# Ordering rework in a hand-synchronised two-layer graph attention kernel: score buffer reuse, PSUM ring waits, V replication semaphores and the residual staging slots

A Trainium2 kernel in raw Bass, reviewed for correctness before it was run.

## The reference

~~~python
import numpy as np
import jax
import jax.numpy as jnp
def _softmax(x, axis=-1):
    return jax.nn.softmax(x, axis=axis)
def _gelu(x):
    return jax.nn.gelu(x, approximate=True)
def _silu(x):
    return jax.nn.silu(x)
def _sigmoid(x):
    return jax.nn.sigmoid(x)
def _layernorm(x, axis=-1, eps=1e-05):
    m = jnp.mean(x, axis=axis, keepdims=True)
    v = jnp.var(x, axis=axis, keepdims=True)
    return (x - m) / jnp.sqrt(v + eps)
def _scatter_add(tgt, idx, src, axis=0):
    return tgt.at[idx].add(src)
def _segment_sum(src, seg, n):
    return jax.ops.segment_sum(src, seg, n)
kernel_name = 'mk_adj_preln_d2_adj_r2_afdf91'
def setup_inputs(seed: int=0):
    np.random.seed(seed)
    _w = jnp.asarray
    def _rec_inputs():
        import jax
        import jax.numpy as jnp
        _gk = jax.random.key(seed)
        x = -0.0001538 + 1 * jax.random.normal(jax.random.fold_in(_gk, 1), (16, 512, 384), jnp.float32)
        _w = (1.0 + jnp.arange(512, dtype=jnp.float32)) ** (-0.5)
        _w = _w / _w.mean()
        _pij = jnp.clip(0.015625 * _w[:, None] * _w[None, :], 0.0, 1.0)
        _a = jax.random.uniform(jax.random.fold_in(_gk, 2), (16, 512, 512)) < _pij
        _af = _a.astype(jnp.float32)
        _af = _af * jax.random.uniform(jax.random.fold_in(_gk, 3), (16, 512, 512), jnp.float32, 0.05, 0.999992)
        adj = _af
        return (x, adj)
    x, adj = _rec_inputs()
    def _L0_gnn_setup():
        import jax, jax.numpy as jnp
        import numpy as np
        B, N, D, H = (8, 512, 384, 12)
        HD = D // H
        def _split_heads(x):
            b, n, _ = x.shape
            return x.reshape(b, n, H, HD).transpose(0, 2, 1, 3)
        key = jax.random.key(seed)
        ks = jax.random.split(key, 10)
        input_graph = jax.random.normal(ks[0], (B, N, D), dtype=jnp.float32)
        u = jax.random.uniform(ks[1], (B, N, N), dtype=jnp.float32)
        keep = jax.random.uniform(ks[2], (B, N, N)) < 0.15
        adj = jnp.where(keep, u, 0.0)
        s = 1.0 / np.sqrt(D)
        Wq = jax.random.normal(ks[3], (D, D), dtype=jnp.float32) * s
        bq = jnp.zeros((D,), dtype=jnp.float32)
        Wk = jax.random.normal(ks[4], (D, D), dtype=jnp.float32) * s
        bk = jnp.zeros((D,), dtype=jnp.float32)
        Wv = jax.random.normal(ks[5], (D, D), dtype=jnp.float32) * s
        bv = jnp.zeros((D,), dtype=jnp.float32)
        beta = jnp.asarray(0.1, dtype=jnp.float32)
        return {'input_graph': input_graph, 'adj': adj, 'Wq': Wq, 'bq': bq, 'Wk': Wk, 'bk': bk, 'Wv': Wv, 'bv': bv, 'beta': beta}
    _L0_gnn_all = _L0_gnn_setup()
    _L0_gnn_in = {k: v for k, v in _L0_gnn_all.items() if k in ('Wq', 'bq', 'Wk', 'bk', 'Wv', 'bv', 'beta')}
    del _L0_gnn_all
    def _L1_gnn_setup():
        import jax, jax.numpy as jnp
        import numpy as np
        NUM_HEADS = 12
        HIDDEN = 384
        HEAD = HIDDEN // NUM_HEADS
        B, N = (16, 256)
        key = jax.random.key(seed)
        ks = jax.random.split(key, 9)
        s = 0.02
        return {'x': jax.random.normal(ks[0], (B, N, HIDDEN), jnp.float32), 'spatial_encoding': jax.random.normal(ks[1], (B, N, N), jnp.float32), 'edge_encoding': jax.random.normal(ks[2], (B, N, N), jnp.float32), 'Wq': jax.random.normal(ks[3], (HIDDEN, HIDDEN), jnp.float32) * s, 'Wk': jax.random.normal(ks[4], (HIDDEN, HIDDEN), jnp.float32) * s, 'Wv': jax.random.normal(ks[5], (HIDDEN, HIDDEN), jnp.float32) * s, 'bv': jax.random.normal(ks[6], (HIDDEN,), jnp.float32) * s, 'Wo': jax.random.normal(ks[7], (HIDDEN, HIDDEN), jnp.float32) * s, 'bo': jax.random.normal(ks[8], (HIDDEN,), jnp.float32) * s}
    _L1_gnn_all = _L1_gnn_setup()
    _L1_gnn_in = {k: v for k, v in _L1_gnn_all.items() if k in ('Wq', 'Wk', 'Wv', 'bv', 'Wo', 'bo')}
    del _L1_gnn_all
    return {'x': x, 'adj': adj, 'L0_gnn_Wq': _L0_gnn_in['Wq'], 'L0_gnn_bq': _L0_gnn_in['bq'], 'L0_gnn_Wk': _L0_gnn_in['Wk'], 'L0_gnn_bk': _L0_gnn_in['bk'], 'L0_gnn_Wv': _L0_gnn_in['Wv'], 'L0_gnn_bv': _L0_gnn_in['bv'], 'L0_gnn_beta': _L0_gnn_in['beta'], 'L1_gnn_Wq': _L1_gnn_in['Wq'], 'L1_gnn_Wk': _L1_gnn_in['Wk'], 'L1_gnn_Wv': _L1_gnn_in['Wv'], 'L1_gnn_bv': _L1_gnn_in['bv'], 'L1_gnn_Wo': _L1_gnn_in['Wo'], 'L1_gnn_bo': _L1_gnn_in['bo']}
def reference(x, adj, L0_gnn_Wq, L0_gnn_bq, L0_gnn_Wk, L0_gnn_bk, L0_gnn_Wv, L0_gnn_bv, L0_gnn_beta, L1_gnn_Wq, L1_gnn_Wk, L1_gnn_Wv, L1_gnn_bv, L1_gnn_Wo, L1_gnn_bo):
    import jax
    import jax.numpy as jnp
    def _L0_gnn_ref(input_graph, adj, Wq, bq, Wk, bk, Wv, bv, beta):
        import jax, jax.numpy as jnp
        import numpy as np
        B, N, D, H = (8, 512, 384, 12)
        HD = D // H
        def _split_heads(x):
            b, n, _ = x.shape
            return x.reshape(b, n, H, HD).transpose(0, 2, 1, 3)
        q = _split_heads(input_graph @ Wq + bq)
        k = _split_heads(input_graph @ Wk + bk)
        v = _split_heads(input_graph @ Wv + bv)
        scores = jnp.einsum('bhqd,bhkd->bhqk', q, k) / jnp.sqrt(jnp.asarray(HD, input_graph.dtype))
        adj_e = adj[:, None, :, :]
        scores = scores + beta * adj_e
        scores = jnp.where(adj_e > 0, scores, jnp.asarray(-9000000000000000.0, scores.dtype))
        probs = jax.nn.softmax(scores, axis=-1)
        out = jnp.einsum('bhqk,bhkd->bhqd', probs, v)
        return out.transpose(0, 2, 1, 3).reshape(input_graph.shape[0], input_graph.shape[1], D)
    def _L1_gnn_ref(x, spatial_encoding, edge_encoding, Wq, Wk, Wv, bv, Wo, bo):
        import jax, jax.numpy as jnp
        import numpy as np
        NUM_HEADS = 12
        HIDDEN = 384
        HEAD = HIDDEN // NUM_HEADS
        B, N = (16, 256)
        b, n, h = x.shape
        scale = jnp.asarray(HIDDEN, x.dtype) ** (-0.5)
        q = (x @ Wq.T).reshape(b, n, NUM_HEADS, HEAD)
        k = (x @ Wk.T).reshape(b, n, NUM_HEADS, HEAD)
        v = (x @ Wv.T + bv).reshape(b, n, NUM_HEADS, HEAD)
        bias = (spatial_encoding + edge_encoding)[:, None]
        scores = jnp.einsum('bqhd,bkhd->bhqk', q, k) * scale + bias
        row_nonzero = jnp.any(scores != 0, axis=-1, keepdims=True)
        scores = jnp.where(row_nonzero, scores, -jnp.inf)
        p = jax.nn.softmax(scores, axis=-1)
        p = jnp.nan_to_num(p)
        out = jnp.einsum('bhqk,bkhd->bqhd', p, v).reshape(b, n, h)
        return out @ Wo.T + bo
    h = jnp.maximum(_layernorm(x, axis=-1), 0.0)
    x = x + _L0_gnn_ref(h, adj, L0_gnn_Wq, L0_gnn_bq, L0_gnn_Wk, L0_gnn_bk, L0_gnn_Wv, L0_gnn_bv, L0_gnn_beta)
    h = jnp.maximum(_layernorm(x, axis=-1), 0.0)
    x = x + _L1_gnn_ref(h, adj, adj, L1_gnn_Wq, L1_gnn_Wk, L1_gnn_Wv, L1_gnn_bv, L1_gnn_Wo, L1_gnn_bo)
    return x
_drawn_inputs = setup_inputs
def setup_inputs(seed=0):
    import zlib
    import numpy as np
    out = dict(_drawn_inputs(seed))
    spreads = {'L0_gnn_bq': (0.0, 0.698), 'L0_gnn_bk': (0.0, 2.0), 'L0_gnn_bv': (0.0, 0.1)}
    factors = {'L1_gnn_Wq': 61.904, 'L1_gnn_Wk': 62.316, 'L1_gnn_bv': 6.98, 'L1_gnn_bo': 3.32}
    for name, (base, spread) in spreads.items():
        noise = np.random.default_rng([zlib.crc32(name.encode()), seed]).standard_normal(out[name].shape)
        drawn = base * np.exp(spread * noise) if base else spread * noise
        out[name] = jnp.asarray(drawn.astype(out[name].dtype))
    for name, factor in factors.items():
        out[name] = (out[name] * factor).astype(out[name].dtype)
    return out
~~~

## The kernel before

This version failed with a data race:

~~~text
RaceCondition: Single-core race (core 0)
WRITE(s) without proper synchronization with prior op READ(s) which is DVE instruction #33, but this WRITE is only synchronized with DVE instructions through #32.
Prior Instruction I-4593 : DVE StreamTranspose wait:S[exp_done_0]>=4 out=[dt.float32@pt_set:[[16384, 128], [1, 2048]]] in=[dt.float32@s_set:[[4096, 128], [1, 2048]]]  update:S[turned_0]++1
Current Instruction I-4596 : DVE TENSOR_TENSOR_REDUCE_ADD_MIN out=[dt.float32@s_set:[[4096, 128], [1, 512]], dt.float32@nmax0_set+8:[[16, 128], [1, 1]]] in=[dt.float32@sc_set:[[2048, 128], [1, 512]], dt.float32@bias0_set+1024:[[2048, 128], [1, 512]], 300000000000000000000000000000000000000, 1] isa_opcode=174 verify=True op_name=TENSOR_TENSOR_REDUCE_ADD_MIN rd1_en=True subdim=0 shape=CustomDveShape.TTSS imm2=0.0 row=1 perf_max=0 stateful=False 
~~~

~~~python
from contextlib import ExitStack
import concourse.bass as bass
from concourse import mybir
F32 = mybir.dt.float32
F32R = mybir.dt.float32r
ACT = mybir.ActivationFunctionType
ALU = mybir.AluOpType
B, N, D, H = 16, 512, 384, 12
HD = D // H
P = 128
NT = N // P
DT = D // P
HC = P // HD
STEPS = DT
QUADS = P // HD
KB = N // HD
UNITS = HC * NT
RING = 4
PT_SLOTS = 2 * NT
COPIES = QUADS * QUADS
def chunk_ahead(c, n):
    return (c + n) // DT, (c + n) % DT
def others(c, t, layer):
    d1, a1 = chunk_ahead(c, 1)
    d0, a0 = chunk_ahead(c, -1)
    out = []
    if t == 0:
        out += [("qk", d1, 2 * a1)]
    if t == 1:
        out += [("spread", d0, a0)] if layer else []
        out += [("pv", d0, a0)]
    if t == 2:
        out += [("qk", d1, 2 * a1 + 1)]
    if t == 3 and layer:
        out += [("zero", 0, c)]
    more = {
        (0, 0): [("v", 0, 3)],
        (0, 2): [("post", -1, 0)],
        (0, 3): [("post", -1, 1), ("post", -1, 2)],
        (1, 0): [("post", -1, 3)],
        (1, 2): [("hT", 1, i) for i in range(DT)],
        (2, 2): [("v", 1, 0)],
        (2, 3): [("v", 1, 1), ("v", 1, 2)],
    }
    return out + more.get((c, t), [])
def opening():
    return [("hT", 1, i) for i in range(DT)] + [("qk", 1, 0), ("qk", 1, 1)] + [("v", 1, i) for i in range(3)]
def closing(layer):
    out = [("spread", -1, DT - 1)] if layer else []
    return out + [("pv", -1, DT - 1)] + [("post", -1, i) for i in range(NT)]
def runs(part, d):
    return not (part == "first" and d < 0 or part == "last" and d > 0)
def in_step(part, c, t, layer):
    return [x for x in others(c, t, layer) if runs(part, x[1]) and not (part == "first" and c == 0 and x[0] in ("pv", "spread"))]
def step_before(part, c, t, layer):
    if t:
        return in_step(part, c, t - 1, layer)
    if c:
        return in_step(part, c - 1, NT - 1, layer)
    if part == "first":
        return []
    return [(k, d - 1, i) for k, d, i in others(DT - 1, NT - 1, layer)]
class Ring:
    def __init__(self, layer):
        body = [x for c in range(STEPS) for t in range(NT) for x in others(c, t, layer)]
        self.slot, self.replaces = {}, {}
        held = [None] * RING
        at = 0
        for part, graph in (("opening", -1), ("first", 0), ("middle", 1), ("middle again", 2), ("last", 3), ("closing", 4)):
            items = {"opening": opening(), "closing": closing(layer)}.get(part)
            if items is None:
                items = [x for c in range(STEPS) for t in range(NT) for x in in_step(part, c, t, layer)]
            for kind, d, i in items:
                banks = range(RING) if kind == "pv" else [at % RING]
                at = 0 if kind == "pv" else at + 1
                self.slot[part, kind, d, i] = banks[0]
                self.replaces[part, kind, d, i] = [(k, g - graph, n) for k, g, n in dict.fromkeys(held[s] for s in banks if held[s])]
                for s in banks:
                    held[s] = (kind, graph + d, i)
        for (part, *item), s in list(self.slot.items()):
            if part == "middle again":
                assert self.slot["middle", *item] == s
                assert self.replaces["middle", *item] == self.replaces[part, *item]
        for part, frm in (("first", "opening"), ("middle", "middle"), ("last", "middle"), ("closing", "last")):
            for kind, d, i in others(DT - 1, NT - 1, layer):
                if (frm, kind, d, i) in self.slot:
                    self.slot.setdefault((part, kind, d - 1, i), self.slot[frm, kind, d, i])
def layer_program(nc, layer, x_in, adj, wq, wk, wv, wo, bq, bk, bv, bo, beta, x_out, mem):
    scale = float(HD) ** -0.5 if layer == 0 else float(D) ** -0.5
    masked = 2.0 ** 56
    ring = Ring(layer)
    m = mem
    per_graph = {"qk": 2 * DT, "hT": DT, "v": NT, "post": NT, "zero": DT, "spread": DT, "pv": DT}
    with ExitStack() as ctx:
        def sem(name):
            return ctx.enter_context(nc.semaphore(f"{name}_{layer}"))
        weights_in, x_loaded, adj_loaded = sem("weights_in"), sem("x_loaded"), sem("adj_loaded")
        res_loaded, x_stored, vrep_in = sem("res_loaded"), sem("x_stored"), sem("vrep_in")
        const_set, ident_cleared, small_done = sem("const_set"), sem("ident_cleared"), sem("small_done")
        scores_ready, scores_done, exp_done, turned = sem("scores_ready"), sem("scores_done"), sem("exp_done"), sem("turned")
        ready = {k: sem(f"{k}_ready") for k in per_graph}
        done = {k: sem(f"{k}_done") for k in per_graph}
        recip_dve, recip_done, keep_step, ksum_done = sem("recip_dve"), sem("recip_done"), sem("keep_step"), sem("ksum_done")
        v_added = sem("v_added")
        stats_done, mv_done, rstd_step, h_done = sem("stats_done"), sem("mv_done"), sem("rstd_step"), sem("h_done")
        hT_high, weights_high, weights_split = sem("hT_high"), sem("weights_high"), sem("weights_split")
        mask_done, bias_done, res_done, settled = sem("mask_done"), sem("bias_done"), sem("res_done"), sem("settled")
        block = ctx.enter_context(nc.Block())
        WEIGHTS = 6 if layer else 7
        def nth(kind, b, i):
            return per_graph[kind] * b + i + 1
        def settle(eng):
            eng.sem_inc(settled, 1)
        def slab(par, a, d=0):
            return (par + d + a) % 2
        def q_order(ap):
            return ap.rearrange("p (t q e) -> p q t e", q=QUADS, e=HD)
        @block.sync
        def _(sp):
            for dst, src in list(zip(m.wraw, (wq, wk, wv))) + ([(m.wo[:], wo)] if layer else []):
                sp.dma_start(dst, src.rearrange("(t p) n -> p t n", p=P)).then_inc(weights_in, 16)
            for dst, src in [(m.bvb, bv)] + ([(m.bob, bo)] if layer else []):
                sp.dma_start(dst[:], src.rearrange("(a n) -> a n", a=1).to_broadcast([P, D])).then_inc(weights_in, 16)
            if layer == 0:
                sp.dma_start(m.bq[:], bq).then_inc(weights_in, 16)
                sp.dma_start(m.bk[:], bk).then_inc(weights_in, 16)
                sp.dma_start(m.beta[:], beta.rearrange("(a n) -> a n", a=1).to_broadcast([P, 1])).then_inc(weights_in, 16)
            def load_x(b):
                sp.dma_start(m.xin[:], x_in[b].rearrange("(t p) n -> p t n", p=P)).then_inc(x_loaded, 16)
            def load_adj(b, par):
                sp.dma_start(m.bias[par][:], adj[b].rearrange("(t p) n -> p t n", p=P)).then_inc(adj_loaded, 16)
            def load_residual(b):
                sp.dma_start(m.res[:], x_in[b].rearrange("(t p) n -> p t n", p=P)).then_inc(res_loaded, 16)
            def store(b):
                if layer:
                    sp.wait_ge(done["post"], nth("post", b, NT - 1))
                else:
                    sp.wait_ge(res_done, NT * (b + 1))
                settle(sp)
                sp.dma_start(x_out[b].rearrange("(t p) n -> p t n", p=P), m.res[:]).then_inc(x_stored, 16)
            def replicate(part, b, c):
                if c == 0:
                    sp.wait_ge(v_added, NT * (b + 1))
                    settle(sp)
                if part != "first":
                    sp.wait_ge(ready["pv"], nth("pv", b - 1, c))
                settle(sp)
                for n in range(QUADS):
                    for to in range(QUADS):
                        dst = m.vrep[HD * to:HD * (to + 1), c, :, :].rearrange("p (i n) e -> p n i e", n=QUADS)[:, n]
                        sp.dma_start(dst, m.v[HD * n:HD * (n + 1), :, P * c:P * (c + 1)]).then_inc(vrep_in, 16)
            def body(part, b, par):
                if runs(part, 1):
                    sp.wait_ge(ready["hT"], nth("hT", b, DT - 1))
                    settle(sp)
                    load_x(b + 1)
                    sp.wait_ge(bias_done, NT * (b + 1))
                    if part != "first":
                        sp.wait_ge(scores_done, UNITS * DT * b)
                    settle(sp)
                    load_adj(b + 1, 1 - par)
                for c in range(STEPS):
                    replicate(part, b, c)
                if part != "first":
                    store(b - 1)
                    sp.wait_ge(x_stored, 16 * b)
                    settle(sp)
                    load_residual(b)
            load_x(0)
            load_adj(0, 0)
            load_residual(0)
            body("first", 0, 0)
            with sp.Fori(0, (B - 2) // 2) as pair:
                body("middle", pair * 2 + 1, 1)
                body("middle", pair * 2 + 2, 0)
            body("last", B - 1, (B - 1) % 2)
            store(B - 1)
            sp.wait_ge(x_stored, 16 * B)
        @block.tensor
        def _(pe):
            halves = [(t, x, y) for t in range(DT) for x, y in ((0, 0), (0, 1), (1, 0))]
            def scores(b, d, a, t, par, opens=False):
                s = DT * (b + d) + a
                if t == 0:
                    pe.wait_ge(done["qk"], nth("qk", b + d, 2 * a + 1))
                if not opens:
                    pe.wait_ge(scores_done, UNITS * s + HC * t)
                at = slab(par, a, d)
                for j in range(HC):
                    rows = slice(HD * j, HD * (j + 1))
                    mm = nc.tensor.matmul(m.sc[:, j, :], m.q[rows, at, P * t:P * (t + 1)], m.k[rows, at, :], start=True, stop=True)
                mm.then_inc(scores_ready, 1)
            def item(part, kind, d, i, b, par):
                g = b + d
                to = m.ring[:, ring.slot[part, kind, d, i], :]
                for k0, d0, i0 in ring.replaces[part, kind, d, i]:
                    pe.wait_ge(done[k0], nth(k0, b + d0, i0))
                if kind == "hT":
                    pe.wait_ge(h_done, NT * (g + 1))
                    for t in range(NT):
                        mm = nc.tensor.transpose(to[:, P * t:P * (t + 1)], m.xin[:, t, P * i:P * (i + 1)], m.ident[:])
                if kind == "qk":
                    pe.wait_ge(done["hT"], nth("hT", g, DT - 1))
                    w, a = (m.wq, m.wk)[i % 2], i // 2
                    for n, (t, x, y) in enumerate(halves):
                        mm = nc.tensor.matmul(to, w[y][:, t, P * a:P * (a + 1)], m.hT[x][:, t, :], start=n == 0, stop=n == 3 * DT - 1)
                if kind == "v":
                    for n, (t, x, y) in enumerate(halves):
                        mm = nc.tensor.matmul(to[:, 0:D], m.hT[x][:, t, P * i:P * (i + 1)], m.wv[y][:, t, :], start=n == 0, stop=n == 3 * DT - 1)
                if kind == "zero":
                    at = slab(par, i, d)
                    pe.wait_ge(ksum_done, DT * g + i + 1)
                    for t in range(NT):
                        mm = nc.tensor.matmul(to[:, HC * t:HC * (t + 1)], m.q[:, at, P * t:P * (t + 1)], m.ksum[:, at, :], start=True, stop=True)
                if kind == "spread":
                    pe.wait_ge(recip_done, DT * g + i + 1)
                    for t in range(NT):
                        for j in range(HC):
                            mm = nc.tensor.matmul(to[HD * j:HD * (j + 1), P * t:P * (t + 1)],
                                                  m.recip[(par + d) % 2][:, t, HC * i + j:HC * i + j + 1].to_broadcast([P, HD]),
                                                  m.ident[:], start=True, stop=True)
                if kind == "pv":
                    s = DT * g + i
                    at = slab(par, i, d)
                    pe.wait_ge(vrep_in, 16 * COPIES * (s + 1))
                    pe.wait_ge(turned, NT * (s + 1))
                    settle(pe)
                    for kb in range(KB):
                        for quad in range(QUADS):
                            rows = slice(HD * quad, HD * (quad + 1))
                            for j in range(HC):
                                mm = nc.tensor.matmul(m.ring[HD * j:HD * (j + 1), quad, 0:P], m.vrep[rows, i, kb, HD * j:HD * (j + 1)],
                                                      m.pt[rows, NT * at:NT * (at + 1), N * j + HD * kb:N * j + HD * (kb + 1)],
                                                      start=kb == 0, stop=kb == KB - 1)
                if kind == "post":
                    if i == 0:
                        pe.wait_ge(done["pv"], DT * (g + 1))
                    for t in range(DT):
                        o = m.oT[:, t, P * i:P * (i + 1)]
                        if layer:
                            mm = nc.tensor.matmul(to[:, 0:D], o, m.wo[:, t, :], start=t == 0, stop=t == DT - 1)
                        else:
                            mm = nc.tensor.transpose(to[:, P * t:P * (t + 1)], o, m.ident[:])
                mm.then_inc(ready[kind], 1)
            def body(part, b, par):
                for c in range(STEPS):
                    for t in range(NT):
                        if t + 1 < NT:
                            scores(b, 0, c, t + 1, par)
                        else:
                            d1, a1 = chunk_ahead(c, 1)
                            if runs(part, d1):
                                scores(b, d1, a1, 0, par)
                        for kind, d, i in in_step(part, c, t, layer):
                            item(part, kind, d, i, b, par)
            pe.wait_ge(const_set, m.consts)
            for kind, d, i in opening():
                if kind == "qk" and i == 0:
                    pe.wait_ge(weights_in, 16 * WEIGHTS)
                    pe.wait_ge(weights_split, 3)
                item("opening", kind, d, i, -1, 1)
            scores(0, 0, 0, 0, 0, opens=True)
            body("first", 0, 0)
            with pe.Fori(0, (B - 2) // 2) as pair:
                body("middle", pair * 2 + 1, 1)
                body("middle", pair * 2 + 2, 0)
            body("last", B - 1, (B - 1) % 2)
            for kind, d, i in closing(layer):
                item("closing", kind, d, i, B, B % 2)
        @block.vector
        def _(dve):
            def scores(part, b, c, t, par):
                s = DT * b + c
                at = slab(par, c)
                if t == 0 and layer and not (part == "first" and c < 2):
                    dve.wait_ge(recip_done, s - 1)
                if c == 0 and t == 0:
                    dve.wait_ge(bias_done, NT * (b + 1))
                dve.wait_ge(scores_ready, NT * s + t + 1)
                settle(dve)
                for j in range(HC):
                    nc.vector.tensor_tensor_reduce(out=m.s[:, t % 2, N * j:N * (j + 1)], in0=m.sc[:, j, :], in1=m.bias[par][:, t, :],
                                                   scale=1.0, scalar=3.0e38, op0=ALU.add, op1=ALU.min,
                                                   accum_out=m.nmax[at][:, t, j:j + 1]).then_inc(scores_done, 1)
            def turn(part, b, c, t, par):
                s = DT * b + c
                dve.wait_ge(exp_done, UNITS * s + HC * (t + 1))
                if t == 0 and not (part == "first" and c < 2):
                    dve.wait_ge(ready["pv"], s - 1)
                nc.vector.transpose(out=m.pt[:, NT * slab(par, c) + t, :], in_=m.s[:, t % 2, :]).then_inc(turned, 1)
            def recip(b, c, par):
                s = DT * b + c
                nc.vector.reciprocal(m.recip[par][:, :, HC * c:HC * (c + 1)], m.sums[slab(par, c)][:]).then_inc(recip_dve, 1)
            def item(part, kind, d, i, b, par):
                g = b + d
                frm = m.ring[:, ring.slot[part, kind, d, i], :]
                if kind == "hT":
                    dve.wait_ge(hT_high, nth("hT", g, i))
                    nc.vector.scalar_tensor_tensor(out=m.hT[1][:, i, :], in0=frm, scalar=0.0, in1=m.hT[0][:, i, :].bitcast(F32),
                                                   op0=ALU.add, op1=ALU.subtract).then_inc(done["hT"], 1)
                if kind == "zero":
                    dve.wait_ge(ready["zero"], nth("zero", g, i))
                    nc.vector.tensor_tensor(m.rowsum[slab(par, i, d)][:], frm[:, 0:UNITS].rearrange("p (t j) -> p t j", t=NT),
                                            m.biassum[(par + d) % 2][:].to_broadcast([P, NT, HC]), ALU.add).then_inc(done["zero"], 1)
                if kind == "pv" and layer:
                    dve.wait_ge(ready["pv"], nth("pv", g, i))
                    dve.wait_ge(done["spread"], nth("spread", g, i))
                    nc.vector.tensor_tensor(q_order(m.oT[:, i, :]), m.ring[:, :, 0:P].rearrange("p q (t e) -> p q t e", e=HD),
                                            q_order(m.rspread[:]), ALU.mult).then_inc(done["pv"], 1)
                if kind == "post":
                    dve.wait_ge(ready["post"], nth("post", g, i))
                    if layer:
                        if i == 0:
                            dve.wait_ge(res_done, g + 1)
                        nc.vector.tensor_tensor(m.res[:, i, :], frm[:, 0:D], m.res[:, i, :], ALU.add).then_inc(done["post"], 1)
                    else:
                        if i >= 2:
                            dve.wait_ge(res_done, NT * g + i - 1)
                        nc.vector.tensor_tensor(m.onorm[:, i % 2, :].rearrange("p (h e) -> p h e", h=H),
                                                frm[:, 0:D].rearrange("p (h e) -> p h e", h=H),
                                                m.recip[(par + d) % 2][:, i, :].rearrange("p (h o) -> p h o", o=1).to_broadcast([P, H, HD]),
                                                ALU.mult).then_inc(done["post"], 1)
            def stats(g, opens, tiles):
                if tiles[0] == 0:
                    dve.wait_ge(x_loaded, 16 * (g + 1))
                for t in tiles:
                    nc.vector.bn_stats(m.stats[:, t, :], m.xin[:, t, :]).then_inc(stats_done, 1)
            def aggregate(g, opens):
                if not opens:
                    dve.wait_ge(h_done, NT * g)
                dve.wait_ge(stats_done, NT * (g + 1))
                settle(dve)
                for t in range(NT):
                    nc.vector.bn_aggr(m.mv[:, t, :], m.stats[:, t, :]).then_inc(mv_done, 1)
            def body(part, b, par):
                for c in range(STEPS):
                    d0, a0 = chunk_ahead(c, -1)
                    for t in range(NT):
                        scores(part, b, c, t, par)
                        for kind, d, i in step_before(part, c, t, layer):
                            item(part, kind, d, i, b, par)
                        if t:
                            turn(part, b, c, t - 1, par)
                        elif not (part == "first" and c == 0):
                            turn("first" if part == "first" else "middle", b + d0, a0, NT - 1, (par + d0) % 2)
                            recip(b + d0, a0, (par + d0) % 2)
                        if runs(part, 1):
                            if (c, t) == (0, 2):
                                stats(b + 1, False, (0, 1))
                            if (c, t) == (0, 3):
                                stats(b + 1, False, (2, 3))
                            if (c, t) == (1, 0):
                                aggregate(b + 1, False)
            dve.wait_ge(const_set, m.consts)
            stats(0, True, range(NT))
            aggregate(0, True)
            if layer == 0:
                dve.wait_ge(weights_in, 16 * WEIGHTS)
                nc.vector.tensor_scalar(m.nbeta[:], m.beta[:], -1.0, None, ALU.mult).then_inc(small_done, 1)
                nc.vector.tensor_scalar(m.bqs[:], m.bq[:], -scale, None, ALU.mult).then_inc(small_done, 1)
            for n, w in enumerate((m.wq, m.wk, m.wv)):
                dve.wait_ge(weights_high, n + 1)
                nc.vector.scalar_tensor_tensor(out=w[1][:], in0=m.wraw[n], scalar=0.0, in1=w[0][:].bitcast(F32),
                                               op0=ALU.add, op1=ALU.subtract).then_inc(weights_split, 1)
            for i in range(DT):
                item("opening", "hT", 1, i, -1, 1)
            body("first", 0, 0)
            with dve.Fori(0, (B - 2) // 2) as pair:
                body("middle", pair * 2 + 1, 1)
                body("middle", pair * 2 + 2, 0)
            body("last", B - 1, (B - 1) % 2)
            if layer:
                item("closing", "zero", -1, DT - 1, B, B % 2)
            turn("middle", B - 1, DT - 1, NT - 1, (B - 1) % 2)
            recip(B - 1, DT - 1, (B - 1) % 2)
            for kind, d, i in closing(layer):
                item("closing", kind, d, i, B, B % 2)
        @block.scalar
        def _(act):
            def exp(part, b, c, t, j, par):
                s = DT * b + c
                at = slab(par, c)
                if t == 0 and j == 0 and not (part == "first" and c < 2):
                    act.wait_ge(recip_dve, s - 1)
                act.wait_ge(scores_done, UNITS * s + HC * t + j + 1)
                tile = m.s[:, t % 2, N * j:N * (j + 1)]
                nc.scalar.activation(tile, tile, ACT.Exp, bias=m.nmax[at][:, t, j:j + 1], scale=-1.0,
                                     accum_out=m.sums[at][:, t, j:j + 1]).then_inc(exp_done, 1)
            def relu(g, tiles):
                if tiles[0] == 0:
                    act.wait_ge(rstd_step, 4 * (g + 1))
                for t in tiles:
                    nc.scalar.activation(m.xin[:, t, :], m.xin[:, t, :], ACT.Relu, bias=m.nmr[:, t:t + 1],
                                         scale=m.rstd[:, t:t + 1]).then_inc(h_done, 1)
            def bias(g, par, i):
                if i == 0:
                    act.wait_ge(adj_loaded, 16 * (g + 1))
                tile = m.bias[par][:, i, :]
                nc.scalar.activation(tile, tile, ACT.Copy, scale=-2.0, accum_out=m.biassum[par][:, i, :]).then_inc(bias_done, 1)
            def item(part, kind, d, i, b, par):
                g = b + d
                frm = m.ring[:, ring.slot[part, kind, d, i], :]
                if kind == "hT":
                    act.wait_ge(ready["hT"], nth("hT", g, i))
                    nc.scalar.activation(m.hT[0][:, i, :], frm, ACT.Copy).then_inc(hT_high, 1)
                if kind == "qk":
                    act.wait_ge(ready["qk"], nth("qk", g, i))
                    a = i // 2
                    to = (m.q, m.k)[i % 2][:, slab(par, a, d), :]
                    if layer == 0 and i % 2 == 0:
                        nc.scalar.activation(to, frm, ACT.Identity, bias=m.bqs[:, a:a + 1], scale=-scale).then_inc(done["qk"], 1)
                    elif layer == 0:
                        nc.scalar.activation(to, frm, ACT.Identity, bias=m.bk[:, a:a + 1]).then_inc(done["qk"], 1)
                    elif i % 2 == 0:
                        nc.scalar.activation(to, frm, ACT.Copy, scale=-scale).then_inc(done["qk"], 1)
                    else:
                        if not (part == "opening" and a == 0):
                            act.wait_ge(ksum_done, DT * g + a)
                        nc.scalar.activation(to, frm, ACT.Copy, accum_out=m.ksum1[:]).then_inc(done["qk"], 1)
                if kind == "v":
                    act.wait_ge(ready["v"], nth("v", g, i))
                    if part != "opening" and i == 0:
                        act.wait_ge(vrep_in, 16 * COPIES * DT * g)
                    nc.scalar.activation(m.v[:, i, :], frm[:, 0:D], ACT.Copy).then_inc(done["v"], 1)
                if kind == "spread":
                    act.wait_ge(ready["spread"], nth("spread", g, i))
                    if not (part == "first" and d == 0 and i == 0):
                        act.wait_ge(done["pv"], DT * g + i)
                    nc.scalar.activation(m.rspread[:], frm, ACT.Copy).then_inc(done["spread"], 1)
                if kind == "pv" and layer == 0:
                    act.wait_ge(ready["pv"], nth("pv", g, i))
                    nc.scalar.activation(q_order(m.oT[:, i, :]), m.ring[:, :, 0:P].rearrange("p q (t e) -> p q t e", e=HD),
                                         ACT.Copy).then_inc(done["pv"], 1)
            def first_ones(items):
                return [x for x in items[:1] if x[0] != "pv"]
            def body(part, b, par):
                for c in range(STEPS):
                    for t in range(NT):
                        exp(part, b, c, t, 0, par)
                        exp(part, b, c, t, 1, par)
                        before = step_before(part, c, t, layer)
                        for kind, d, i in before:
                            if (kind, d, i) not in first_ones(before):
                                item(part, kind, d, i, b, par)
                        exp(part, b, c, t, 2, par)
                        exp(part, b, c, t, 3, par)
                        if runs(part, 1):
                            if layer and (c, t) in ((0, 1), (0, 2), (0, 3), (1, 0)):
                                bias(b + 1, 1 - par, NT * c + t - 1)
                            if (c, t) == (1, 1):
                                relu(b + 1, (0, 1))
                            if (c, t) == (1, 2):
                                relu(b + 1, (2, 3))
                        for kind, d, i in first_ones(in_step(part, c, t, layer)):
                            item(part, kind, d, i, b, par)
            act.wait_ge(weights_in, 16 * WEIGHTS)
            for n, w in enumerate((m.wq, m.wk, m.wv)):
                nc.scalar.activation(w[0][:], m.wraw[n], ACT.Copy).then_inc(weights_high, 1)
            relu(0, range(NT))
            for i in range(DT):
                item("opening", "hT", 1, i, -1, 1)
            if layer:
                for i in range(NT):
                    bias(0, 0, i)
            else:
                act.wait_ge(small_done, 2)
            for kind, d, i in opening():
                if kind != "hT":
                    item("opening", kind, d, i, -1, 1)
            body("first", 0, 0)
            with act.Fori(0, (B - 2) // 2) as pair:
                body("middle", pair * 2 + 1, 1)
                body("middle", pair * 2 + 2, 0)
            body("last", B - 1, (B - 1) % 2)
            for kind, d, i in closing(layer):
                item("closing", kind, d, i, B, B % 2)
        @block.gpsimd
        def _(pool):
            def rstd(g, opens):
                n = 4 * g
                pool.wait_ge(mv_done, NT * (g + 1))
                if not opens:
                    pool.wait_ge(h_done, NT * g)
                nc.gpsimd.tensor_tensor(m.veps[:], m.mv[:, :, 1], m.eps[:], ALU.add).then_inc(rstd_step, 1)
                pool.wait_ge(rstd_step, n + 1)
                nc.gpsimd.tensor_tensor(m.rstd[:], m.veps[:], m.neghalf[:], ALU.pow).then_inc(rstd_step, 1)
                pool.wait_ge(rstd_step, n + 2)
                nc.gpsimd.tensor_tensor(m.meanr[:], m.mv[:, :, 0], m.rstd[:], ALU.mult).then_inc(rstd_step, 1)
                pool.wait_ge(rstd_step, n + 3)
                nc.gpsimd.tensor_tensor(m.nmr[:], m.meanr[:], m.negone[:], ALU.mult).then_inc(rstd_step, 1)
            def bias(g, par, i, opens=False):
                n = NT * g + i
                tile = m.bias[par][:, i, :]
                if i == 0:
                    pool.wait_ge(adj_loaded, 16 * (g + 1))
                if not (opens and i == 0):
                    pool.wait_ge(bias_done, n)
                settle(pool)
                nc.gpsimd.tensor_scalar(m.mask[:], tile, 0.0, masked, ALU.is_le, ALU.mult).then_inc(mask_done, 1)
                pool.wait_ge(mask_done, 2 * n + 1)
                nc.gpsimd.tensor_tensor(tile, tile, m.nbeta[:].to_broadcast([P, N]), ALU.mult).then_inc(mask_done, 1)
                pool.wait_ge(mask_done, 2 * n + 2)
                nc.gpsimd.tensor_tensor(tile, tile, m.mask[:], ALU.add).then_inc(bias_done, 1)
            def add_bv(g, i):
                pool.wait_ge(done["v"], nth("v", g, i))
                nc.gpsimd.tensor_tensor(m.v[:, i, :], m.v[:, i, :], m.bvb[:], ALU.add).then_inc(v_added, 1)
            def add_residual(g, i):
                if i == 0:
                    pool.wait_ge(res_loaded, 16 * (g + 1))
                pool.wait_ge(done["post"], nth("post", g, i))
                nc.gpsimd.tensor_tensor(m.res[:, i, :], m.res[:, i, :], m.onorm[:, i % 2, :], ALU.add).then_inc(res_done, 1)
            def add_bo(b):
                pool.wait_ge(res_loaded, 16 * (b + 1))
                nc.gpsimd.tensor_tensor(m.res[:], m.res[:], m.bob[:].rearrange("p (a n) -> p a n", a=1).to_broadcast([P, NT, D]),
                                        ALU.add).then_inc(res_done, 1)
            def sum_k(g, a, at):
                pool.wait_ge(done["qk"], nth("qk", g, 2 * a + 1))
                settle(pool)
                nc.gpsimd.tensor_scalar(m.ksum[:, at, :], m.headmask[:], m.ksum1[:], None, ALU.mult).then_inc(ksum_done, 1)
            def keep(b, c, par):
                s = DT * b + c
                at = slab(par, c)
                pool.wait_ge(done["zero"], s + 1)
                settle(pool)
                nc.gpsimd.tensor_scalar(m.mz[:], m.nmax[at][:], 0.0, None, ALU.is_equal).then_inc(keep_step, 1)
                nc.gpsimd.tensor_scalar(m.rz[:], m.rowsum[at][:], 0.0, None, ALU.is_equal).then_inc(keep_step, 1)
                pool.wait_ge(keep_step, 4 * s + 2)
                nc.gpsimd.tensor_tensor(m.mz[:], m.mz[:], m.rz[:], ALU.mult).then_inc(keep_step, 1)
                pool.wait_ge(keep_step, 4 * s + 3)
                settle(pool)
                nc.gpsimd.tensor_scalar(m.mz[:], m.mz[:], -1.0, 1.0, ALU.mult, ALU.add).then_inc(keep_step, 1)
                pool.wait_ge(keep_step, 4 * s + 4)
                pool.wait_ge(recip_dve, s + 1)
                r = m.recip[par][:, :, HC * c:HC * (c + 1)]
                nc.gpsimd.tensor_tensor(r, r, m.mz[:], ALU.mult).then_inc(recip_done, 1)
            def body(part, b, par):
                for c in range(STEPS):
                    d0, a0 = chunk_ahead(c, -1)
                    d1, a1 = chunk_ahead(c, 1)
                    for t in range(NT):
                        if layer and t == 0 and not (part == "first" and c == 0):
                            keep(b + d0, a0, (par + d0) % 2)
                        if layer and t == 3 and runs(part, d1):
                            sum_k(b + d1, a1, slab(par, a1, d1))
                        if (c, t) == (0, 0):
                            add_bv(b, 1)
                            add_bv(b, 2)
                        if (c, t) == (0, 1):
                            add_bv(b, 3)
                        if (c, t) == (2, 3) and runs(part, 1):
                            add_bv(b + 1, 0)
                        if runs(part, 1):
                            if (c, t) == (1, 1):
                                rstd(b + 1, False)
                            if layer == 0 and (c, t) in ((0, 2), (1, 1), (1, 2), (1, 3)):
                                bias(b + 1, 1 - par, {(0, 2): 0, (1, 1): 1, (1, 2): 2, (1, 3): 3}[c, t])
                        if layer == 0 and part != "first":
                            if (c, t) == (0, 3):
                                add_residual(b - 1, 0)
                            if (c, t) == (1, 0):
                                add_residual(b - 1, 1)
                                add_residual(b - 1, 2)
                            if (c, t) == (1, 1):
                                add_residual(b - 1, 3)
                        if layer and (c, t) == (2, 2):
                            add_bo(b)
            nc.gpsimd.memset(m.neghalf[:], -0.5).then_inc(const_set, 1)
            nc.gpsimd.memset(m.negone[:], -1.0).then_inc(const_set, 1)
            nc.gpsimd.memset(m.eps[:], 1e-5).then_inc(const_set, 1)
            nc.gpsimd.memset(m.ident[:], 0.0).then_inc(ident_cleared, 1)
            nc.gpsimd.memset(m.headmask[:], 1.0).then_inc(ident_cleared, 1)
            pool.wait_ge(ident_cleared, 2)
            nc.gpsimd.affine_select(out=m.ident[:], in_=m.ident[:], compare_op=ALU.not_equal, fill=1.0, base=0,
                                    pattern=[[-1, P]], channel_multiplier=1).then_inc(const_set, 1)
            nc.gpsimd.affine_select(out=m.headmask[:], in_=m.headmask[:], compare_op=ALU.is_ge, fill=0.0, base=0,
                                    pattern=[[-HD, HC]], channel_multiplier=1).then_inc(ident_cleared, 1)
            pool.wait_ge(ident_cleared, 3)
            nc.gpsimd.affine_select(out=m.headmask[:], in_=m.headmask[:], compare_op=ALU.is_ge, fill=0.0, base=HD - 1,
                                    pattern=[[HD, HC]], channel_multiplier=-1).then_inc(const_set, 1)
            pool.wait_ge(const_set, m.consts)
            pool.wait_ge(weights_in, 16 * WEIGHTS)
            rstd(0, True)
            if layer == 0:
                pool.wait_ge(small_done, 2)
                for i in range(NT):
                    bias(0, 0, i, opens=True)
            else:
                sum_k(0, 0, 0)
            add_bv(0, 0)
            body("first", 0, 0)
            with pool.Fori(0, (B - 2) // 2) as pair:
                body("middle", pair * 2 + 1, 1)
                body("middle", pair * 2 + 2, 0)
            body("last", B - 1, (B - 1) % 2)
            if layer:
                keep(B - 1, DT - 1, (B - 1) % 2)
            else:
                for i in range(NT):
                    add_residual(B - 1, i)
class Memory:
    def __init__(self, nc, ctx):
        def sb(name, shape, dt=F32):
            return ctx.enter_context(nc.sbuf_tensor(name, shape, dt))
        def ps(name, shape):
            return ctx.enter_context(nc.psum_tensor(name, shape, F32))
        self.consts = 5
        self.wq, self.wk, self.wv = ([sb(f"{n}{i}", [P, DT, D], F32R) for i in range(2)] for n in ("wq", "wk", "wv"))
        self.wo = sb("wo", [P, DT, D])
        self.bq, self.bqs, self.bk = sb("bq", [P, DT]), sb("bqs", [P, DT]), sb("bk", [P, DT])
        self.bvb, self.bob = sb("bvb", [P, D]), sb("bob", [P, D])
        self.beta, self.nbeta = sb("beta", [P, 1]), sb("nbeta", [P, 1])
        self.ident, self.headmask = sb("ident", [P, P]), sb("headmask", [P, HC])
        self.neghalf, self.negone, self.eps = (sb(n, [P, NT]) for n in ("neghalf", "negone", "eps"))
        self.xin, self.res = sb("xin", [P, NT, D]), sb("res", [P, NT, D])
        self.stats, self.mv = sb("stats", [P, NT, 6]), sb("mv", [P, NT, 2])
        self.veps, self.rstd, self.meanr, self.nmr = (sb(n, [P, NT]) for n in ("veps", "rstd", "meanr", "nmr"))
        self.hT = [sb(f"hT{i}", [P, DT, N], F32R) for i in range(2)]
        self.q, self.k = sb("q", [P, 2, N]), sb("k", [P, 2, N])
        self.v = sb("v", [P, NT, D])
        self.vrep = sb("vrep", [P, DT, KB, P])
        self.bias = [sb(f"bias{i}", [P, NT, N]) for i in range(2)]
        self.biassum = [sb(f"biassum{i}", [P, NT, 1]) for i in range(2)]
        self.mask = sb("mask", [P, N])
        self.rspread = self.mask
        self.s = sb("s", [P, 2, HC * N])
        self.pt = sb("pt", [P, PT_SLOTS, HC * N])
        self.wraw = [self.pt[:, i, 0:DT * D].rearrange("p (t n) -> p t n", t=DT) for i in range(3)]
        self.nmax = [sb(f"nmax{i}", [P, NT, HC]) for i in range(2)]
        self.rowsum = [sb(f"rowsum{i}", [P, NT, HC]) for i in range(2)]
        self.sums = [sb(f"sums{i}", [P, NT, HC]) for i in range(2)]
        self.mz, self.rz = sb("mz", [P, NT, HC]), sb("rz", [P, NT, HC])
        self.recip = [sb(f"recip{i}", [P, NT, H]) for i in range(2)]
        self.ksum1, self.ksum = sb("ksum1", [P, 1]), sb("ksum", [P, 2, HC])
        self.oT = sb("oT", [P, DT, N])
        self.onorm = self.wo[:, 0:2, :]
        self.sc = ps("sc", [P, HC, N])
        self.ring = ps("ring", [P, RING, N])
def two_attention_layers(nc: bass.Bass, x, adj, wq0, bq0, wk0, bk0, wv0, bv0, beta0, wq1, wk1, wv1, bv1, wo1, bo1, out):
    x1 = nc.dram_tensor("x_between", [B, N, D], F32, kind="Internal").ap()
    with ExitStack() as ctx:
        mem = Memory(nc, ctx)
        layer_program(nc, 0, x, adj, wq0, wk0, wv0, None, bq0, bk0, bv0, None, beta0, x1, mem)
        layer_program(nc, 1, x1, adj, wq1, wk1, wv1, wo1, None, None, bv1, bo1, None, out, mem)
def kernel(x, adj, L0_gnn_Wq, L0_gnn_bq, L0_gnn_Wk, L0_gnn_bk, L0_gnn_Wv, L0_gnn_bv, L0_gnn_beta,
           L1_gnn_Wq, L1_gnn_Wk, L1_gnn_Wv, L1_gnn_bv, L1_gnn_Wo, L1_gnn_bo):
    import numpy as _np
    import concourse.bacc as _bacc
    from concourse import mybir as _mybir
    from concourse.bass_utils import run_bass_kernel_spmd as _run
    def columns(a):
        return _np.asarray(a).reshape(-1, 128).T
    ins = {
        "x": x, "adj": adj,
        "wq0": L0_gnn_Wq, "bq0": columns(L0_gnn_bq), "wk0": L0_gnn_Wk, "bk0": columns(L0_gnn_bk),
        "wv0": L0_gnn_Wv, "bv0": L0_gnn_bv, "beta0": _np.asarray(L0_gnn_beta).reshape(1),
        "wq1": _np.asarray(L1_gnn_Wq).T, "wk1": _np.asarray(L1_gnn_Wk).T, "wv1": _np.asarray(L1_gnn_Wv).T,
        "bv1": L1_gnn_bv, "wo1": _np.asarray(L1_gnn_Wo).T, "bo1": L1_gnn_bo,
    }
    nc = _bacc.Bacc("TRN2", target_bir_lowering=False, num_devices=1)
    arrays, args = {}, []
    for name, a in ins.items():
        a = _np.ascontiguousarray(a)
        arrays[f"in_{name}"] = a
        args.append(nc.dram_tensor(f"in_{name}", a.shape, _mybir.dt.from_np(a.dtype), kind="ExternalInput").ap())
    out = nc.dram_tensor("out_x", (16, 512, 384), _mybir.dt.float32, kind="ExternalOutput").ap()
    two_attention_layers(nc, *args, out)
    r = _run(nc, [arrays], core_ids=[0])
    return r.results[0]["out_x"]
~~~

## The change

The version makes explicit the orderings that engine program order had been trusted to give. Score writes on the Vector engine now wait for the transpose that last read the same half of `m.s`, the V copies count on one semaphore per chunk, and each `onorm` slot waits for its last reader. The PSUM ring keeps one wait per kind of previous holder, since each kind finishes in order. Vector work on ring items moves behind the transpose and reciprocal of the same step.

~~~diff
--- before.py
+++ after.py
@@ -73,9 +73,10 @@
             for kind, d, i in items:
                 banks = range(RING) if kind == "pv" else [at % RING]
                 at = 0 if kind == "pv" else at + 1
                 self.slot[part, kind, d, i] = banks[0]
-                self.replaces[part, kind, d, i] = [(k, g - graph, n) for k, g, n in dict.fromkeys(held[s] for s in banks if held[s])]
+                self.replaces[part, kind, d, i] = [
+                    (k, g - graph, n) for k, (g, n) in sorted({h[0]: h[1:] for h in sorted(held[s] for s in banks if held[s])}.items())]
                 for s in banks:
                     held[s] = (kind, graph + d, i)
         for (part, *item), s in list(self.slot.items()):
             if part == "middle again":
@@ -94,9 +95,9 @@
     with ExitStack() as ctx:
         def sem(name):
             return ctx.enter_context(nc.semaphore(f"{name}_{layer}"))
         weights_in, x_loaded, adj_loaded = sem("weights_in"), sem("x_loaded"), sem("adj_loaded")
-        res_loaded, x_stored, vrep_in = sem("res_loaded"), sem("x_stored"), sem("vrep_in")
+        res_loaded, x_stored, vrep_in = sem("res_loaded"), sem("x_stored"), [sem(f"vrep_in_{c}") for c in range(DT)]
         const_set, ident_cleared, small_done = sem("const_set"), sem("ident_cleared"), sem("small_done")
         scores_ready, scores_done, exp_done, turned = sem("scores_ready"), sem("scores_done"), sem("exp_done"), sem("turned")
         ready = {k: sem(f"{k}_ready") for k in per_graph}
         done = {k: sem(f"{k}_done") for k in per_graph}
@@ -134,9 +135,9 @@
             def store(b):
                 if layer:
                     sp.wait_ge(done["post"], nth("post", b, NT - 1))
                 else:
-                    sp.wait_ge(res_done, NT * (b + 1))
+                    sp.wait_ge(res_done, NT * (b + 1) + 2)
                 settle(sp)
                 sp.dma_start(x_out[b].rearrange("(t p) n -> p t n", p=P), m.res[:]).then_inc(x_stored, 16)
             def replicate(part, b, c):
                 if c == 0:
@@ -147,15 +148,16 @@
                 settle(sp)
                 for n in range(QUADS):
                     for to in range(QUADS):
                         dst = m.vrep[HD * to:HD * (to + 1), c, :, :].rearrange("p (i n) e -> p n i e", n=QUADS)[:, n]
-                        sp.dma_start(dst, m.v[HD * n:HD * (n + 1), :, P * c:P * (c + 1)]).then_inc(vrep_in, 16)
+                        sp.dma_start(dst, m.v[HD * n:HD * (n + 1), :, P * c:P * (c + 1)]).then_inc(vrep_in[c], 16)
             def body(part, b, par):
                 if runs(part, 1):
                     sp.wait_ge(ready["hT"], nth("hT", b, DT - 1))
                     settle(sp)
                     load_x(b + 1)
                     sp.wait_ge(bias_done, NT * (b + 1))
+                    settle(sp)
                     if part != "first":
                         sp.wait_ge(scores_done, UNITS * DT * b)
                     settle(sp)
                     load_adj(b + 1, 1 - par)
@@ -221,9 +223,9 @@
                                                   m.ident[:], start=True, stop=True)
                 if kind == "pv":
                     s = DT * g + i
                     at = slab(par, i, d)
-                    pe.wait_ge(vrep_in, 16 * COPIES * (s + 1))
+                    pe.wait_ge(vrep_in[i], 16 * COPIES * (g + 1))
                     pe.wait_ge(turned, NT * (s + 1))
                     settle(pe)
                     for kb in range(KB):
                         for quad in range(QUADS):
@@ -275,8 +277,10 @@
                 if t == 0 and layer and not (part == "first" and c < 2):
                     dve.wait_ge(recip_done, s - 1)
                 if c == 0 and t == 0:
                     dve.wait_ge(bias_done, NT * (b + 1))
+                if not (part == "first" and c == 0 and t < 2):
+                    dve.wait_ge(turned, NT * s + t - 1)
                 dve.wait_ge(scores_ready, NT * s + t + 1)
                 settle(dve)
                 for j in range(HC):
                     nc.vector.tensor_tensor_reduce(out=m.s[:, t % 2, N * j:N * (j + 1)], in0=m.sc[:, j, :], in1=m.bias[par][:, t, :],
@@ -313,10 +317,11 @@
                         if i == 0:
                             dve.wait_ge(res_done, g + 1)
                         nc.vector.tensor_tensor(m.res[:, i, :], frm[:, 0:D], m.res[:, i, :], ALU.add).then_inc(done["post"], 1)
                     else:
-                        if i >= 2:
-                            dve.wait_ge(res_done, NT * g + i - 1)
+                        if i == 0:
+                            dve.wait_ge(recip_dve, DT * (g + 1))
+                        dve.wait_ge(res_done, NT * g + i + 1)
                         nc.vector.tensor_tensor(m.onorm[:, i % 2, :].rearrange("p (h e) -> p h e", h=H),
                                                 frm[:, 0:D].rearrange("p (h e) -> p h e", h=H),
                                                 m.recip[(par + d) % 2][:, i, :].rearrange("p (h o) -> p h o", o=1).to_broadcast([P, H, HD]),
                                                 ALU.mult).then_inc(done["post"], 1)
@@ -336,15 +341,15 @@
                 for c in range(STEPS):
                     d0, a0 = chunk_ahead(c, -1)
                     for t in range(NT):
                         scores(part, b, c, t, par)
-                        for kind, d, i in step_before(part, c, t, layer):
-                            item(part, kind, d, i, b, par)
                         if t:
                             turn(part, b, c, t - 1, par)
                         elif not (part == "first" and c == 0):
                             turn("first" if part == "first" else "middle", b + d0, a0, NT - 1, (par + d0) % 2)
                             recip(b + d0, a0, (par + d0) % 2)
+                        for kind, d, i in step_before(part, c, t, layer):
+                            item(part, kind, d, i, b, par)
                         if runs(part, 1):
                             if (c, t) == (0, 2):
                                 stats(b + 1, False, (0, 1))
                             if (c, t) == (0, 3):
@@ -419,9 +424,10 @@
                         nc.scalar.activation(to, frm, ACT.Copy, accum_out=m.ksum1[:]).then_inc(done["qk"], 1)
                 if kind == "v":
                     act.wait_ge(ready["v"], nth("v", g, i))
                     if part != "opening" and i == 0:
-                        act.wait_ge(vrep_in, 16 * COPIES * DT * g)
+                        for copied in vrep_in:
+                            act.wait_ge(copied, 16 * COPIES * g)
                     nc.scalar.activation(m.v[:, i, :], frm[:, 0:D], ACT.Copy).then_inc(done["v"], 1)
                 if kind == "spread":
                     act.wait_ge(ready["spread"], nth("spread", g, i))
                     if not (part == "first" and d == 0 and i == 0):
@@ -563,8 +569,10 @@
                             if (c, t) == (1, 1):
                                 add_residual(b - 1, 3)
                         if layer and (c, t) == (2, 2):
                             add_bo(b)
+            if layer == 0:
+                nc.gpsimd.memset(m.onorm[:], 0.0).then_inc(res_done, 2)
             nc.gpsimd.memset(m.neghalf[:], -0.5).then_inc(const_set, 1)
             nc.gpsimd.memset(m.negone[:], -1.0).then_inc(const_set, 1)
             nc.gpsimd.memset(m.eps[:], 1e-5).then_inc(const_set, 1)
             nc.gpsimd.memset(m.ident[:], 0.0).then_inc(ident_cleared, 1)
~~~

## The check

The check is the build for the chip, then a run in the instruction-level simulator with its race detector on. The run must end, and the outputs must be finite and agree with the reference within bounds. The ways it can end:

A. it passes
B. a data race: two accesses to the same memory (SBUF, PSUM or DRAM) that nothing orders, a PSUM bank conflict among them
C. a semaphore race: a wait that different increments can meet, or an increment or clear that is not ordered with a wait and can change what the wait sees
D. deadlock or hang: instructions wait on each other for ever, whether the build finds the cycle, the simulator stops, or the run times out
E. NaN or inf turns up in an output or on the way
F. wrong values: finite, but they differ from the reference by more than the check allows
G. a read of memory that was never written or still holds another tile's data, or an access out of bounds
H. the build refuses the kernel: no space, an operand or instruction that the hardware rules do not allow, or a check of the builder such as low-precision accumulation
I. the chip stops the program with an error

## The review, before the run

**`m.s` reuse, the reported race.** `scores(c,t)` writes half `t % 2`, last read by the transpose two tiles earlier. That transpose is number `NT*s + (t-2) + 1`, which is the awaited `NT * s + t - 1`.
- At t=0 this names tile 2 of the previous chunk, issued in step (c-1,3). At t=1 it names tile 3, issued in step (c,0).
- Both precede the wait in DVE order, so it cannot block itself. The skipped case (`first`, c=0, t<2) has no earlier reader.

**`vrep_in`.** In `first`, copies for c=0..2 are in flight together, so one counter could be filled by the wrong chunk. Now each chunk adds 16·16 per graph, and PE waits for `16 * COPIES * (g + 1)`.
- Copies for b+1 on one counter start only after `ready["pv"]` of b, so rounds cannot mix.
- ACT waits on all three counters at 256·g before rewriting `m.v`.

**`res_done`, layer 0.** The memset adds 2. Post number n = 4g+i waits for n+1, which is 2+(n-1), so the reader of slot n-2 has finished.
- The store waits for `NT * (b + 1) + 2`, after all four adds.
- Post 2 needs `add_residual(g,0)`, which of the posts needs only post 0. There is no cycle.
- The +2 on a compute instruction is unusual. It is the first Pool instruction and carries no wait.

**Ring.** Each `done[kind]` is raised by one engine in (graph, index) order, so the maximum per kind covers the rest.
- Layer 1 was walked: `pv` at (0,1) replaces v, qk and spread. The spread is consumed at the end of the same ACT step, before anything needs `pv`.
- `v(0,3)` replaces `zero(-1,2)`, consumed in DVE step (0,0).
- Closing `pv` waits for zero, spread and the previous `pv`; all are issued.

**New DVE order.** Items of PE step τ-1 run after `turn(τ-1)`, which needs ACT's exps of τ-1. Those need PE items of τ-2 at most. PE scores are issued before the items of each step, so no cycle appears.

**Same-engine hazards.**
- Post reads `recip`: covered by the new `recip_dve` wait.
- `recip` rewritten two graphs later: ordered through post, then `pv`, then `ready["pv"]` in `turn`.
- `stats` and `mv`: `stats_done`, `h_done`, and `x_loaded` through `ready["hT"]`.
- Pool `mask`, `veps`, `rstd`, `meanr`: each step has its wait.
- `m.mz`: `keep(s+1)` rewrites it without waiting on `recip_done`. However, `done["zero"]` for s+1 follows DVE `scores(s+2,0)`, which waited `recip_done` ≥ s+1. In closing, DVE's `pv(46)` waited on the spread, which waited for 47.
- `biassum`: ACT rewrites it after exps whose scores follow the `zero` read.
- `ksum1` and `rspread`: `ksum_done` and `done["pv"]`.
- `nmax` and `sums`: `recip_done`, `exp_done`, `recip_dve`.

**DMA buffers.** `xin`, `bias`, `res` and `vrep` are reloaded only after their last reader signals. Weight waits use full totals: 7·16 in layer 0, 6·16 in layer 1. `wraw` aliases `pt`, and the first `turn` follows scores that PE issued after `weights_split`.

**PSUM.** `sc` gets one bank per head. In `pv`, row tile `quad` writes bank `quad` and head j its own partition quadrant. By the Trainium skill's PSUM page, a start flag clears only that bank and quadrant, so the 16 open groups do not disturb each other.

**Numerics.** 2^56 absorbs any score, so an empty row becomes uniform, as in the reference. Signs, head order, `q_order` and the 32×32 block transpose agree with the V layout. The f32r split drops only low×low.

**Least trust.** Layer 1 has not run yet: the earlier version stopped in layer 0's first chunk. `keep`, `zero` and `spread` rest on transitive chains, and the hand-over between blocks relies on the block's own barrier and semaphore handling.

A 62%, B 17%, C 6%, D 4%, E 1%, F 4%, G 1%, H 4%, I 1%.

Forecast: A

## The result

The version passed the check. It also gave the right result on a Trainium2 chip.

## Why

**The race that was reported.** The earlier run names the pair. The reader is a `StreamTranspose` that waits for `exp_done_0` ≥ 4, which is `turn` of tile 0. The writer takes bias offset 1024 = 2·512 and `nmax` offset 8 = 2·4, which is tile 2, head 0 of the first chunk. Both touch half 0 of `m.s`, both run on the Vector engine, and only program order lay between them.

The new line is `dve.wait_ge(turned, NT * s + t - 1)`. For s = 0, t = 2 it asks for 1, the increment of that transpose. For t = 0 it asks for 4s − 1, tile 2 of the previous chunk; for t = 1 it asks for 4s, tile 3. Each is the last reader of the half about to be written.

One less would leave the same race. One more would name a transpose that DVE issues only after the waiting score write, and DVE would block on itself.

**V copies.** In `first`, the copies of the three chunks can be in flight together. PE now waits on `vrep_in[i]` for `16 * COPIES * (g + 1)`, 256 per graph on that chunk's own counter. With the former single counter, completions of a later chunk could have filled the count. The Trainium skill's page "DMA: Bandwidth & Descriptors" states this hazard. A graph's copies of one chunk wait for `ready["pv"]` of the graph before, so rounds on one counter do not mix.

**`onorm` slots.** The memset gives `res_done` a start of 2, and post number n = 4g + i waits for n + 1. That means n − 1 finished additions, so the reader of post n − 2, which used the same slot, is done. The store was moved by the same 2, to `NT * (b + 1) + 2`. Left at `NT * (b + 1)`, it could have sent tiles 2 and 3 before their additions.

**`recip` into post.** `dve.wait_ge(recip_dve, DT * (g + 1))` covers all three reciprocals of the graph. They are issued before the post item, so the wait can be met.

**Ring waits.** In layer 1's middle body, after `pv` at (2,1) the slots fill as qk 0, v0 1, zero 2, v1 3, v2 0, then at (0,0) qk 1, v3 2, and at (0,1) spread 3. The next `pv` therefore replaces v2, qk, v3 and spread. The new dictionary keeps the largest index per kind, so PE waits for v3, which covers v2 because ACT finishes them in order. Keeping the smaller would here have left v3 covered through the spread wait alone, since ACT issues the spread copy after the v3 copy. In layer 0, which has no spread, `pv` at (0,1) replaces qk, v3, v1 and v2, and keeping the smallest would have let `pv` overwrite bank 1 before ACT copied v3 out.

**Progress.** DVE now runs `turn` before the items of the previous PE step. That `turn` needs ACT's exponentials of the previous step, which need PE items of two steps back at most. PE issues the next scores before each step's items, so no cycle arises.

**Not settled.** The earlier run stopped at its first race, so it decides only the `turned` wait. The other changes were not run one by one. The old ring list already waited on every holder, so its rewrite looks like fewer waits with the same effect. Nothing shown says whether the new DVE order was needed, or whether the old `onorm` and `recip` orderings would have been reported.

## On a chip

The simulator pass leaves open whether hardware timing or PSUM state differs, for example the 16 `pv` groups open at once across banks and quadrants, whose start flags clear per bank and quadrant according to the Trainium skill's page "PSUM — Partial Sum Buffer". Here the result states that the chip also gave the right answer. That does not prove that every possible timing is covered.

## The review in hindsight

The forecast A was right. The deciding step was the count for `m.s`: "which is the awaited `NT * s + t - 1`", worked out at t = 0 and t = 1 together with the place where each awaited transpose is issued. That closed the reported race and showed that DVE cannot wait on itself.

The `res_done` step was also carried through with numbers: the 2 from the memset, the post wait and the store wait were checked against one another. The ring walk agrees with a recount of the slots, including `zero(-1,2)` under `v(0,3)`.

One gap is small. The review walked the `pv` replacement at (0,1) as "v, qk and spread" without saying that two V tiles are held there. There one wait per kind stands for two holders. It relied instead on the general statement that each kind finishes in order, which the code bears out.

## What to carry to other kernels

When a race report names two instructions of one engine, treat program order as no ordering: give the later one a wait, and count which increment belongs to the last reader of that very slot. Check too that the awaited instruction stands earlier in the same queue. When a semaphore gets a starting credit, recount every wait on it with that credit included. Give transfers that may be in flight together and are awaited separately their own completion counters.
